# Earlier bucket padding from its own semaphore, and the final token sums split between the vector engine and GPSIMD

A Trainium2 kernel in raw Bass, reviewed for correctness before it was run.

## The reference

~~~python
import numpy as np
import jax
import jax.numpy as jnp
def _softmax(x, axis=-1):
    return jax.nn.softmax(x, axis=axis)
def _gelu(x):
    return jax.nn.gelu(x, approximate=True)
def _silu(x):
    return jax.nn.silu(x)
def _sigmoid(x):
    return jax.nn.sigmoid(x)
def _layernorm(x, axis=-1, eps=1e-05):
    m = jnp.mean(x, axis=axis, keepdims=True)
    v = jnp.var(x, axis=axis, keepdims=True)
    return (x - m) / jnp.sqrt(v + eps)
def _scatter_add(tgt, idx, src, axis=0):
    return tgt.at[idx].add(src)
def _segment_sum(src, seg, n):
    return jax.ops.segment_sum(src, seg, n)
kernel_name = 'mk_seq_preln_d1_jaxref_r8_6f34af'
def setup_inputs(seed: int=0):
    np.random.seed(seed)
    _w = jnp.asarray
    def _L0_attn_setup():
        import jax, jax.numpy as jnp
        import numpy as np
        B, T, D_IN = (8, 512, 256)
        D_HIDDEN = 256
        D_OUT = 256
        N_BLOCKS = 8
        R_MIN, R_MAX = (0.9, 0.999)
        INIT_IMAG = 0.1
        def _lecun(key, shape, fan_in):
            return (jax.random.normal(key, shape, dtype=jnp.float32) * np.sqrt(1.0 / fan_in)).astype(jnp.float32)
        def _block_diag_linear(x, W, b):
            h, i, j = W.shape
            xb = x.reshape(x.shape[0], x.shape[1], h, i)
            y = jnp.einsum('bthi,hij->bthj', xb, W) + b
            return y.reshape(y.shape[0], y.shape[1], h * j)
        def _linear_scan(a, x):
            def combine(l, r):
                al, bl = l
                ar, br = r
                return (al * ar, ar * bl + br)
            _, h = jax.lax.associative_scan(combine, (a, x), axis=1)
            return h
        def _reference_tuple_inner(x, W_in, b_in, W_gx, b_gx, W_ga, b_ga, a_real, a_imag, W_out, b_out):
            xh = x @ W_in + b_in
            gate_x = jax.nn.sigmoid(_block_diag_linear(xh, W_gx, b_gx))
            gate_a = jax.nn.sigmoid(_block_diag_linear(xh, W_ga, b_ga))
            log_a_re = -8.0 * gate_a * jax.nn.softplus(a_real)
            log_a_im = a_imag * gate_a
            a = jnp.exp(jax.lax.complex(log_a_re, log_a_im))
            a_sq = jnp.exp(jax.lax.complex(2.0 * log_a_re, 2.0 * log_a_im))
            xr, xi = jnp.split(xh, 2, axis=-1)
            xc = jax.lax.complex(xr, xi) * gate_x
            xc = jnp.sqrt(1.0 - a_sq) * xc
            h = _linear_scan(a, xc)
            h_m = jnp.concatenate([h.real, h.imag], axis=-1)
            out = h_m @ W_out + b_out
            h_last = h_m[:, -1]
            return (out, h_last)
        key = jax.random.key(seed)
        ks = jax.random.split(key, 12)
        dh2 = D_HIDDEN // 2
        bin_, bout = (dh2 // N_BLOCKS, None)
        blk_in = D_HIDDEN // N_BLOCKS
        blk_out = dh2 // N_BLOCKS
        u1 = jax.random.uniform(ks[8], (dh2,))
        a_r = 0.5 * jnp.log(u1 * (R_MAX ** 2 - R_MIN ** 2) + R_MIN ** 2 + 1e-08)
        a_real = jnp.log(jnp.exp(-a_r) - 1.0)
        u2 = jax.random.uniform(ks[9], (dh2,))
        a_imag = jnp.pi * INIT_IMAG * u2
        return {'x': jax.random.normal(ks[0], (B, T, D_IN), dtype=jnp.float32), 'W_in': _lecun(ks[1], (D_IN, D_HIDDEN), D_IN), 'b_in': jnp.zeros((D_HIDDEN,), jnp.float32), 'W_gx': _lecun(ks[2], (N_BLOCKS, blk_in, blk_out), blk_in), 'b_gx': _lecun(ks[3], (N_BLOCKS, blk_out), blk_in), 'W_ga': _lecun(ks[4], (N_BLOCKS, blk_in, blk_out), blk_in), 'b_ga': _lecun(ks[5], (N_BLOCKS, blk_out), blk_in), 'a_real': a_real, 'a_imag': a_imag, 'W_out': _lecun(ks[6], (D_HIDDEN, D_OUT), D_HIDDEN), 'b_out': jnp.zeros((D_OUT,), jnp.float32)}
    _L0_attn_in = _L0_attn_setup()
    def _L0_ffn_setup():
        import jax, jax.numpy as jnp
        import numpy as np
        B, S, DIM = (4, 64, 256)
        E, INTER = (32, 128)
        G, TOPK_G, TOPK = (8, 4, 6)
        ROUTE_SCALE = 2.5
        SHARED_INTER = 2 * INTER
        def _gate(xf, gate_w):
            scores = jax.nn.sigmoid(xf @ gate_w.T)
            gs = scores.reshape(-1, G, E // G)
            group_scores = gs.max(axis=-1)
            _, gidx = jax.lax.top_k(group_scores, TOPK_G)
            gmask = jnp.any(jnp.arange(G)[None, None, :] == gidx[:, :, None], axis=1)
            masked = jnp.where(gmask[:, :, None], gs, -jnp.inf).reshape(-1, E)
            _, idx = jax.lax.top_k(masked, TOPK)
            w = jnp.take_along_axis(scores, idx, axis=1)
            w = w / jnp.sum(w, axis=-1, keepdims=True) * ROUTE_SCALE
            return (w, idx)
        key = jax.random.key(seed)
        ks = jax.random.split(key, 8)
        sd = 0.02
        return {'x': jax.random.normal(ks[0], (B, S, DIM), jnp.float32), 'gate_w': jax.random.normal(ks[1], (E, DIM), jnp.float32) * sd, 'w11': jax.random.normal(ks[2], (E, INTER, DIM), jnp.float32) * sd, 'w33': jax.random.normal(ks[3], (E, INTER, DIM), jnp.float32) * sd, 'w22': jax.random.normal(ks[4], (E, DIM, INTER), jnp.float32) * sd, 'sw1': jax.random.normal(ks[5], (SHARED_INTER, DIM), jnp.float32) * sd, 'sw2': jax.random.normal(ks[6], (DIM, SHARED_INTER), jnp.float32) * sd, 'sw3': jax.random.normal(ks[7], (SHARED_INTER, DIM), jnp.float32) * sd}
    _L0_ffn_in = _L0_ffn_setup()
    _d = {'L0_attn_x': _L0_attn_in['x'], 'L0_attn_W_in': _L0_attn_in['W_in'], 'L0_attn_b_in': _L0_attn_in['b_in'], 'L0_attn_W_gx': _L0_attn_in['W_gx'], 'L0_attn_b_gx': _L0_attn_in['b_gx'], 'L0_attn_W_ga': _L0_attn_in['W_ga'], 'L0_attn_b_ga': _L0_attn_in['b_ga'], 'L0_attn_a_real': _L0_attn_in['a_real'], 'L0_attn_a_imag': _L0_attn_in['a_imag'], 'L0_attn_W_out': _L0_attn_in['W_out'], 'L0_attn_b_out': _L0_attn_in['b_out'], 'L0_ffn_gate_w': _L0_ffn_in['gate_w'], 'L0_ffn_w11': _L0_ffn_in['w11'], 'L0_ffn_w33': _L0_ffn_in['w33'], 'L0_ffn_w22': _L0_ffn_in['w22'], 'L0_ffn_sw1': _L0_ffn_in['sw1'], 'L0_ffn_sw2': _L0_ffn_in['sw2'], 'L0_ffn_sw3': _L0_ffn_in['sw3']}
    _x0 = _d['L0_attn_x']
    _d['L0_attn_x'] = jax.random.normal(jax.random.fold_in(jax.random.key(seed), 1), (4, 512, 256), dtype=_x0.dtype)
    del _x0
    return _d
def reference(L0_attn_x, L0_attn_W_in, L0_attn_b_in, L0_attn_W_gx, L0_attn_b_gx, L0_attn_W_ga, L0_attn_b_ga, L0_attn_a_real, L0_attn_a_imag, L0_attn_W_out, L0_attn_b_out, L0_ffn_gate_w, L0_ffn_w11, L0_ffn_w33, L0_ffn_w22, L0_ffn_sw1, L0_ffn_sw2, L0_ffn_sw3):
    def _L0_attn_ref(x, W_in, b_in, W_gx, b_gx, W_ga, b_ga, a_real, a_imag, W_out, b_out):
        import jax, jax.numpy as jnp
        import numpy as np
        B, T, D_IN = (8, 512, 256)
        D_HIDDEN = 256
        D_OUT = 256
        N_BLOCKS = 8
        R_MIN, R_MAX = (0.9, 0.999)
        INIT_IMAG = 0.1
        def _lecun(key, shape, fan_in):
            return (jax.random.normal(key, shape, dtype=jnp.float32) * np.sqrt(1.0 / fan_in)).astype(jnp.float32)
        def _block_diag_linear(x, W, b):
            h, i, j = W.shape
            xb = x.reshape(x.shape[0], x.shape[1], h, i)
            y = jnp.einsum('bthi,hij->bthj', xb, W) + b
            return y.reshape(y.shape[0], y.shape[1], h * j)
        def _linear_scan(a, x):
            def combine(l, r):
                al, bl = l
                ar, br = r
                return (al * ar, ar * bl + br)
            _, h = jax.lax.associative_scan(combine, (a, x), axis=1)
            return h
        def _reference_tuple_inner(x, W_in, b_in, W_gx, b_gx, W_ga, b_ga, a_real, a_imag, W_out, b_out):
            xh = x @ W_in + b_in
            gate_x = jax.nn.sigmoid(_block_diag_linear(xh, W_gx, b_gx))
            gate_a = jax.nn.sigmoid(_block_diag_linear(xh, W_ga, b_ga))
            log_a_re = -8.0 * gate_a * jax.nn.softplus(a_real)
            log_a_im = a_imag * gate_a
            a = jnp.exp(jax.lax.complex(log_a_re, log_a_im))
            a_sq = jnp.exp(jax.lax.complex(2.0 * log_a_re, 2.0 * log_a_im))
            xr, xi = jnp.split(xh, 2, axis=-1)
            xc = jax.lax.complex(xr, xi) * gate_x
            xc = jnp.sqrt(1.0 - a_sq) * xc
            h = _linear_scan(a, xc)
            h_m = jnp.concatenate([h.real, h.imag], axis=-1)
            out = h_m @ W_out + b_out
            h_last = h_m[:, -1]
            return (out, h_last)
        return _reference_tuple_inner(x, W_in, b_in, W_gx, b_gx, W_ga, b_ga, a_real, a_imag, W_out, b_out)[0]
    def _L0_ffn_ref(x, gate_w, w11, w33, w22, sw1, sw2, sw3):
        import jax, jax.numpy as jnp
        import numpy as np
        B, S, DIM = (4, 64, 256)
        E, INTER = (32, 128)
        G, TOPK_G, TOPK = (8, 4, 6)
        ROUTE_SCALE = 2.5
        SHARED_INTER = 2 * INTER
        def _gate(xf, gate_w):
            scores = jax.nn.sigmoid(xf @ gate_w.T)
            gs = scores.reshape(-1, G, E // G)
            group_scores = gs.max(axis=-1)
            _, gidx = jax.lax.top_k(group_scores, TOPK_G)
            gmask = jnp.any(jnp.arange(G)[None, None, :] == gidx[:, :, None], axis=1)
            masked = jnp.where(gmask[:, :, None], gs, -jnp.inf).reshape(-1, E)
            _, idx = jax.lax.top_k(masked, TOPK)
            w = jnp.take_along_axis(scores, idx, axis=1)
            w = w / jnp.sum(w, axis=-1, keepdims=True) * ROUTE_SCALE
            return (w, idx)
        xf = x.reshape(-1, DIM)
        T = xf.shape[0]
        w, idx = _gate(xf, gate_w)
        c = jnp.zeros((T, E), xf.dtype).at[jnp.arange(T)[:, None], idx].add(w)
        g = jnp.einsum('td,eid->tei', xf, w11)
        u = jnp.einsum('td,eid->tei', xf, w33)
        act = jax.nn.silu(g) * u
        y = jnp.einsum('tei,te,edi->td', act, c, w22)
        shared = jax.nn.silu(xf @ sw1.T) * (xf @ sw3.T) @ sw2.T
        return (y + shared).reshape(x.shape)
    x = L0_attn_x
    x = x + _L0_attn_ref(_layernorm(x, axis=-1), L0_attn_W_in, L0_attn_b_in, L0_attn_W_gx, L0_attn_b_gx, L0_attn_W_ga, L0_attn_b_ga, L0_attn_a_real, L0_attn_a_imag, L0_attn_W_out, L0_attn_b_out)
    x = x + _L0_ffn_ref(_layernorm(x, axis=-1), L0_ffn_gate_w, L0_ffn_w11, L0_ffn_w33, L0_ffn_w22, L0_ffn_sw1, L0_ffn_sw2, L0_ffn_sw3)
    return x
_drawn_inputs = setup_inputs
def setup_inputs(seed=0):
    import zlib
    import numpy as np
    out = dict(_drawn_inputs(seed))
    spreads = {'L0_attn_b_in': (0.0, 0.1), 'L0_attn_b_out': (0.0, 0.1)}
    factors = {'L0_ffn_gate_w': 6.17,
     'L0_ffn_w11': 5.616,
     'L0_ffn_w33': 5.533,
     'L0_ffn_w22': 5.537,
     'L0_ffn_sw1': 4.066,
     'L0_ffn_sw2': 4.069,
     'L0_ffn_sw3': 4.033}
    for name, (base, spread) in spreads.items():
        noise = np.random.default_rng([zlib.crc32(name.encode()), seed]).standard_normal(out[name].shape)
        drawn = base * np.exp(spread * noise) if base else spread * noise
        out[name] = jnp.asarray(drawn.astype(out[name].dtype))
    for name, factor in factors.items():
        out[name] = (out[name] * factor).astype(out[name].dtype)
    return out
~~~

## The kernel before

This version passed the check below.

Parts that the change does not touch are left out, as marked.

~~~python
import concourse.bass as bass
from concourse import mybir
from concourse.alu_op_type import AluOpType as ALU
from contextlib import ExitStack
import math
def preln_recurrence_moe(nc, x, chan, w_in, gate_bd, w_out, b_out, gate_wt, experts, sw13, sw2, out):
    f32 = mybir.dt.float32
    bf16 = mybir.dt.bfloat16
    i32 = mybir.dt.int32
    u32 = mybir.dt.uint32
    ACT = mybir.ActivationFunctionType
    X = mybir.AxisListType.X
    B, SEQ, D = x.shape
    N = B * SEQ
    P = 128
    KD = D // P
    TS = SEQ // P
    NT = N // P
    E, GRP, TOPG, TOPK = 32, 8, 4, 6
    PER = E // GRP
    ROUTE_SCALE = 2.5
    EPS = 1e-5
    CAP = N + P
    PADROW = E * CAP
    ROW = D + 2
    BLOCKS = N * TOPK // P + E
    EW = KD * 2 * P + D
    SHARED_BEFORE = B // 2
    NXS = 8
    NY = 4
    SKIP = 1 << 20
    MAGIC = 1.5 * 2.0 ** 23
    TWO_PI = 6.283185
    LN2H = 0.5 * math.log(2.0)
    xt_d = x.rearrange("b (t p) d -> b p t d", p=P)
    out_d = out.rearrange("b (t p) d -> (b t) p d", p=P)
    bucket = nc.dram_tensor("bucket_rows", (E * CAP + P, ROW), f32)
    choice = nc.dram_tensor("choice_rows", (N * TOPK, D), f32)
    bucket_ap = bucket.ap()
    choice_ap = choice.ap()
    choice_t = choice_ap.rearrange("(n p k) d -> n p (k d)", p=P, k=TOPK)
    ctx = ExitStack()
    with ctx:
        def sb(name, shape, dt=f32):
            return ctx.enter_context(nc.sbuf_tensor(name, shape, dt))
        def sem(name):
            return ctx.enter_context(nc.semaphore(name))
        W = sb("expert_weights", [P, E * EW])
        UNITS = 40
        EARLY = (E * EW - UNITS * SEQ) // EW
        base = E * EW - UNITS * SEQ
        def unit(u, k=1):
            return W[:, base + u * SEQ: base + (u + k) * SEQ]
        XH = [unit(0, 2), unit(2, 2)]
        SN = [unit(4, 2), unit(6, 2)]
        CS = [unit(8, 2), unit(10, 2)]
        GX = [unit(12), unit(13)]
        RHO = [unit(14), unit(15)]
        T = [unit(16 + i) for i in range(8)]
        XNT = unit(24, 2)
        FR = unit(26, 2)
        XN = unit(28, 2)
        AB = sb("turn_abs", [P, 2 * SEQ])
        GU = unit(30, 2)
        RHO2 = unit(32)
        E2 = unit(33)
        Q = unit(34)
        W1 = unit(35)
        ZR = unit(36)
        M2 = unit(37)
        SR = unit(38)
        RR = unit(39)
        resid = sb("resid", [P, NT, D])
        XN2T = sb("xn2_t", [P, B, KD, SEQ])
        PAYS = sb("payload", [P, 2 * TS, TOPK, ROW])
        PAY = [PAYS[:, 0:TS, :, :], PAYS[:, TS:2 * TS, :, :]]
        PADT = sb("pad_rows", [P, ROW])
# ... lines 78 to 91 left out
        iota_p = sb("iota_p", [P, 1])
        thr = sb("thr", [P, NT])
        cb0 = sb("bucket_base", [P, E])
        cb = sb("bucket_next", [P, E])
        cst = sb("consts", [P, 4])
        ch = sb("chan_derived", [P, 10])
# ... lines 98 to 123 left out
        zero_e = sb("zero_e", [P, E])
        cmpb = oh[:].rearrange("p q e -> p (q e)")[:, 0:E * NT].rearrange("p (e n) -> p e n", n=NT)
        tabf = sb("tabf", [P, 4])
        tabs = sb("tabs", [1, 2 * P + E], i32)
        at = [TS * TOPK * ROW]
        flat = PAYS[:, :, :, :].rearrange("p t k r -> p (t k r)")
        def over_payload(n, w):
            at[0] += n * w
            return flat[:, at[0] - n * w:at[0]].rearrange("p (n w) -> p n w", w=w)
        xs = over_payload(NXS, ROW)
        xT = over_payload(2, D)
# ... lines 135 to 139 left out
        NC = 2 * TS * TOPK * ROW // (TOPK * D)
        SHG = AB
        PS = ctx.enter_context(nc.psum_tensor("PS", [P, 8, 512], f32))
# ... lines 143 to 179 left out
        s_rstd2 = sem("ln2_rstd")
        s_pay = sem("ln2_rows")
        s_xn2p = sem("ln2_transposed_psum")
        s_xn2 = sem("ln2_transposed")
        s_lgp = sem("router_logits_psum")
        s_sc = sem("router_scores")
        s_memb = sem("membership")
        s_posp = sem("positions_psum")
        s_dest = sem("bucket_rows_known")
        s_rep = sem("ln2_rows_repeated")
        s_rowid = sem("output_row_ids")
        s_scat = [sem(f"rows_scattered{b}") for b in range(B)]
        s_tabf = sem("block_table_columns")
        s_tabp = sem("block_table_psum")
        s_tab = sem("block_table")
        s_padt = sem("padding_tile")
        s_pad = sem("padding_written")
        s_shgp = sem("shared_gate_up_psum")
        s_shs = sem("shared_silu")
        s_shh = sem("shared_hidden")
        s_shyp = sem("shared_out_psum")
        s_resid = sem("second_residual")
        s_xs = [sem(f"block_rows{i}") for i in range(NXS)]
        s_xtp = sem("block_transposed_psum")
        s_xt = sem("block_transposed")
        s_gup = sem("block_gate_up_psum")
        s_sg = sem("block_silu")
        s_hh = sem("block_hidden")
        s_hp = sem("hidden_transposed_psum")
        s_ht = sem("hidden_transposed")
        s_yp = sem("block_out_psum")
        s_y = sem("block_out")
        s_ys = [sem(f"block_scattered{i}") for i in range(NY)]
        s_cin = [sem(f"choices_loaded{i}") for i in range(NC)]
        s_fin = sem("token_summed")
        s_out = [sem(f"token_stored{i}") for i in range(4)]
        block = ctx.enter_context(nc.Block())
        class Chain:
            def __init__(self, eng, s):
                self.eng, self.s, self.n = eng, s, 0
            def add(self, ins):
                ins.then_inc(self.s, 1)
                self.n += 1
            def wait(self):
                self.eng.wait_ge(self.s, self.n)
        def at_least(eng, s, n):
            if n > 0:
                eng.wait_ge(s, n)
        def tiles(b):
            return slice(b * TS, (b + 1) * TS)
        def pad_buckets(eng, which):
            for e in which:
                row = eng.value_load(tabs[0:1, 2 * P + e:2 * P + e + 1], min_val=0, max_val=E * CAP)
                eng.dma_start(bucket_ap[bass.ds(row, P), :], PADT[:]).then_inc(s_pad, 16)
        @block.sync
        def _(sp):
            for b in range(B):
                sp.dma_start(resid[:, tiles(b), :], xt_d[b]).then_inc(s_x[b], 16)
                if b == 0:
                    sp.dma_start(w_in_s[:], w_in.rearrange("(k p) n -> p k n", p=P)).then_inc(s_win, 16)
            sp.dma_start(W[:, 0:EARLY * EW].rearrange("p (e w) -> p e w", w=EW), experts[:, 0:EARLY, :]).then_inc(s_wearly, 16)
            sp.dma_start(sw13_s[:], sw13).then_inc(s_shw, 16)
            sp.dma_start(sw2_s[:], sw2).then_inc(s_shw, 16)
            sp.wait_ge(s_padt, 3)
            sp.dma_start(bucket_ap[PADROW:PADROW + P, :], PADT[:]).then_inc(s_pad, 16)
            sp.wait_ge(s_outp, B)
            sp.wait_ge(s_prod, B)
            sp.wait_ge(s_zroot, B)
            sp.dma_start(W[:, EARLY * EW:].rearrange("p (e w) -> p e w", w=EW), experts[:, EARLY:, :]).then_inc(s_wlate, 16)
            sp.wait_ge(s_tab, 1)
            pad_buckets(sp, range(E // 2))
            sp.wait_ge(s_pad, 16 * (E + 1))
            for b in range(B):
                sp.wait_ge(s_scat[b], 16 * TS * TOPK)
            def load_block(j, slot, tail_rounds):
                if tail_rounds is not None:
                    sp.wait_ge(s_ys[slot % NY], tail_rounds)
                row = sp.value_load(tabs[0:1, bass.ds(j, 1)], min_val=0, max_val=E * CAP)
                sp.dma_start(xs[:, slot, :], bucket_ap[bass.ds(row, P), :]).then_inc(s_xs[slot], 16)
            for j in range(NXS):
                load_block(j, j, None)
            with sp.Fori(NXS, BLOCKS, NXS) as i:
                for u in range(NXS):
                    load_block(i + u, u, (i - NXS) * (16 // NY) + 16 * (u // NY + 1))
            for q in range(NY):
                sp.wait_ge(s_ys[q], 16 * (BLOCKS // NY))
            for n in range(NT):
                if n >= NC:
                    sp.wait_ge(s_fin, n - NC + 1)
                sp.dma_start(flat[:, (n % NC) * TOPK * D:(n % NC + 1) * TOPK * D], choice_t[n]).then_inc(s_cin[n % NC], 16)
        @block.gpsimd
        def _(pool):
            pch = Chain(pool, s_pool)
            pch.add(nc.gpsimd.memset(ident[:], 0.0))
            pch.add(nc.gpsimd.memset(tri[:], 1.0))
            pch.wait()
            nc.gpsimd.affine_select(out=ident[:], in_=ident[:], compare_op=ALU.not_equal, fill=1.0, base=0,
                                    pattern=[[-1, P]], channel_multiplier=1).then_inc(s_const, 1)
            nc.gpsimd.affine_select(out=tri[:], in_=tri[:], compare_op=ALU.is_gt, fill=0.0, base=0,
                                    pattern=[[1, P]], channel_multiplier=-1).then_inc(s_const, 1)
            nc.gpsimd.memset(ones[:], 1.0).then_inc(s_const, 1)
            nc.gpsimd.iota(iota_g[:], pattern=[[1, GRP]], base=0, channel_multiplier=0,
                           allow_small_or_imprecise_dtypes=True).then_inc(s_const, 1)
            nc.gpsimd.iota(iota_e[:], pattern=[[1, E]], base=0, channel_multiplier=0,
                           allow_small_or_imprecise_dtypes=True).then_inc(s_const, 1)
            nc.gpsimd.iota(iota_p[:], pattern=[[0, 1]], base=0, channel_multiplier=1,
                           allow_small_or_imprecise_dtypes=True).then_inc(s_const, 1)
            nc.gpsimd.iota(thr[:], pattern=[[P, NT]], base=0, channel_multiplier=0,
                           allow_small_or_imprecise_dtypes=True).then_inc(s_const, 1)
            nc.gpsimd.iota(cb0[:], pattern=[[CAP, E]], base=0, channel_multiplier=0,
                           allow_small_or_imprecise_dtypes=True).then_inc(s_const, 1)
            nc.gpsimd.memset(zero_e[:], 0.0).then_inc(s_const, 1)
            nc.gpsimd.memset(PADT[:, 0:D], 0.0).then_inc(s_padt, 1)
            nc.gpsimd.memset(PADT[:, D + 1:D + 2], 0.0).then_inc(s_padt, 1)
            nc.gpsimd.iota(PADT[:, D:D + 1].bitcast(i32), pattern=[[0, 1]], base=SKIP,
                           channel_multiplier=0).then_inc(s_padt, 1)
            pool.wait_ge(s_small, 48)
            for b in range(B):
                pool.wait_ge(s_xn, b + 1)
                nc.gpsimd.tensor_tensor(resid[:, tiles(b), :], resid[:, tiles(b), :],
                                        bout_s[:].unsqueeze(1).to_broadcast([P, TS, D]), ALU.add).then_inc(s_bout, 1)
            def row_ids(b):
                if b >= 2:
                    pool.wait_ge(s_scat[b - 2], 16 * TS * TOPK)
                nc.gpsimd.iota(PAY[b % 2].bitcast(i32)[:, :, :, D], pattern=[[P * TOPK, TS], [1, TOPK]], base=b * SEQ * TOPK,
                               channel_multiplier=TOPK).then_inc(s_rowid, 1)
            def scatter_rows(b):
                pool.wait_ge(s_rowid, b + 1)
                pool.wait_ge(s_rep, b + 1)
                pool.wait_ge(s_dest, b + 1)
                for t in range(TS):
                    for k in range(TOPK):
                        q = t * TOPK + k
                        nc.gpsimd.indirect_dma_start(
                            out=bucket_ap[:, :], out_offset=bass.IndirectOffsetOnAxis(ap=dest[:, b % 2, q:q + 1], axis=0),
                            in_=PAY[b % 2][:, t, k, :], in_offset=None).then_inc(s_scat[b], 16)
            row_ids(0)
            row_ids(1)
            scatter_rows(0)
            for b in range(1, B):
                scatter_rows(b)
                if b + 1 < B:
                    row_ids(b + 1)
            zero, last, last_row = (pool.alloc_register(n) for n in ("row_zero", "row_last", "row_bound"))
            pool.reg_mov(zero, 0)
            pool.reg_mov(last, N * TOPK - 1)
            def scatter(j, slot, ready):
                pool.wait_ge(s_y, ready)
                pool.reg_add(last_row, zero, last)
                nc.gpsimd.indirect_dma_start(
                    out=choice_ap[:, :], out_offset=bass.IndirectOffsetOnAxis(ap=xs_idx[:, slot, D:D + 1], axis=0),
                    in_=yy[:, slot % NY, :], in_offset=None,
                    bounds_check=last_row, oob_is_err=False).then_inc(s_ys[slot % NY], 16)
            with pool.Fori(0, BLOCKS, NXS) as i:
                for u in range(NXS):
                    scatter(i + u, u, i + u + 1)
        @block.scalar
        def _(act):
            ach = Chain(act, s_act)
            A = nc.scalar.activation
            tables = nc.scalar.preload_act_table_set
            EXP_LN, SILU = "natural_log_exp_and_others", "silu_and_others"
            def rstd(mv, rs, s_in, s_out, b):
                act.wait_ge(s_in, b + 1)
                ach.add(A(rs[:, b, 0, :], mv[:, b, :, 1], ACT.Ln, bias=cst[:, 2:3]))
                ach.wait()
                A(rs[:, b, 1, :], rs[:, b, 0, :], ACT.Exp, scale=-0.5).then_inc(s_out, 1)
            def rstd1(b):
                rstd(mv1, rs1, s_stats1, s_rstd1, b)
# ... lines 349 to 436 left out
            def silu(j, r):
                act.wait_ge(s_gup, j + 1)
                if not isinstance(j, int) or j >= 2:
                    act.wait_ge(s_hh, j - 1)
                A(sg[:, r, :], PS[:, 2 + r, 0:P], ACT.Silu).then_inc(s_sg, 1)
            def hidden_t(j, r):
                act.wait_ge(s_hp, j + 1)
                if not isinstance(j, int) or j >= 2:
                    act.wait_ge(s_yp, j - 1)
                A(hT[:, r, :], PS[:, 4 + r, 0:P], ACT.Copy).then_inc(s_ht, 1)
            def rows_t(j, r):
                act.wait_ge(s_xtp, j + 1)
                if not isinstance(j, int) or j >= 2:
                    act.wait_ge(s_gup, j - 1)
                A(xT[:, r, :], PS[:, r, 0:D], ACT.Copy).then_inc(s_xt, 1)
            tables(SILU)
            act.wait_ge(s_padt, 3)
            act.wait_ge(s_tab, 1)
            pad_buckets(act, range(E // 2, E))
            for b in range(SHARED_BEFORE):
                shared(b)
            def step(s, u):
                if not isinstance(s, int) or 2 <= s <= BLOCKS + 1:
                    silu(s - 2, u % 2)
                if not isinstance(s, int) or 3 <= s <= BLOCKS + 2:
                    hidden_t(s - 3, (u - 3) % 2)
                if not isinstance(s, int) or s < BLOCKS:
                    rows_t(s, u % 2)
            for s in range(NXS):
                step(s, s)
            with act.Fori(NXS, BLOCKS, NXS) as i:
                for u in range(NXS):
                    step(i + u, u)
            for s in range(BLOCKS, BLOCKS + 4):
                step(s, s)
            for b in range(SHARED_BEFORE, B):
                shared(b)
            for n in range(NT):
                act.wait_ge(s_fin, n + 1)
                act.dma_start(out_d[n], resid[:, n, :]).then_inc(s_out[n % 4], 16)
            for q in range(4):
                act.wait_ge(s_out[q], 16 * (NT // 4))
        @block.vector
        def _(dve):
            c = Chain(dve, s_dve)
            V = nc.vector
            TT, TSC, STT = V.tensor_tensor, V.tensor_scalar, V.scalar_tensor_tensor
            M, AD, SU = ALU.mult, ALU.add, ALU.subtract
            def stats(src, b, st, mv, s_out):
                for t in range(TS):
                    c.add(V.bn_stats(st[:, b, t, :], src[:, b * TS + t, :]))
# ... lines 488 to 491 left out
            def ln1_stats(b):
                dve.wait_ge(s_x[b], 16)
                stats(resid, b, st1, mv1, s_stats1)
            def ln1_rows(b):
                dve.wait_ge(s_rstd1, b + 1)
                at_least(dve, s_xntp, b)
                for t in range(TS):
                    ins = TSC(XN[:, t * D:(t + 1) * D], resid[:, b * TS + t, :], mv1[:, b, t, 0:1], rs1[:, b, 1, t:t + 1], SU, M)
                ins.then_inc(s_xn, 1)
            def turns(b):
                dve.wait_ge(s_gates, 2 * b + 2)
                at_least(dve, s_trig, b)
                c.add(V.tensor_tensor_scan(GU[:, SEQ:], GU[:, 0:SEQ], GU[:, 0:SEQ], 0.0, AD, ALU.bypass))
                c.wait()
                c.add(TSC(AB[:], GU, ch[:, 0:1], MAGIC, M, AD))
                c.wait()
                c.add(TSC(AB[:], AB[:], MAGIC, None, SU))
                c.wait()
                c.add(STT(FR, GU, ch[:, 0:1], AB[:], M, SU))
                c.wait()
                TSC(AB[:].bitcast(i32), FR.bitcast(i32), 0x7FFFFFFF, None, ALU.bitwise_and).then_inc(s_turn, 1)
            def z_parts(b):
                p = b % 2
# ... lines 515 to 521 left out
                dve.wait_ge(s_dve, c.n - 1)
                c.add(STT(ZR, W1, 1.0, RHO2, AD, SU))
                STT(M2, W1, 2.0, E2, M, AD).then_inc(s_m2, 1)
            def z_sum(b):
                dve.wait_ge(s_zabs, b + 1)
                c.wait()
                c.add(TT(M2, M2, ZR, AD))
                c.wait()
                TSC(M2, M2, 1e-30, None, ALU.max).then_inc(s_zt, 1)
            def gate_input(b):
                p = b % 2
# ... lines 533 to 545 left out
                dve.wait_ge(s_dve, c.n - 1)
                c.add(TT(T[2], T[2], T[3], AD))
                dve.wait_ge(s_dve, c.n - 1)
                c.add(TT(T[4], T[4], T[5], SU))
            def rotate_back(b):
# ... lines 551 to 557 left out
                dve.wait_ge(s_dve, c.n - 2)
                c.add(TT(T[0], T[0], T[1], AD))
                dve.wait_ge(s_dve, c.n - 1)
                c.add(TT(T[3], T[3], T[5], SU))
            def scan_rotate(b):
                p = b % 2
                s, co = SN[p][:, SEQ:], CS[p][:, SEQ:]
                c.wait()
                c.add(V.tensor_tensor_scan(T[6], RHO[p], T[0], 0.0, M, AD))
                c.add(V.tensor_tensor_scan(T[7], RHO[p], T[3], 0.0, M, AD))
                dve.wait_ge(s_dve, c.n - 1)
# ... lines 569 to 573 left out
            def residual1(b):
                dve.wait_ge(s_outp, b + 1)
                dve.wait_ge(s_bout, b + 1)
                TT(resid[:, tiles(b), :], resid[:, tiles(b), :],
                   PS[:, 6:8, :].rearrange("p a (c d) -> p (a c) d", d=D), AD).then_inc(s_x1, 1)
                dve.wait_ge(s_x1, b + 1)
                stats(resid, b, st2, mv2, s_stats2)
# ... lines 581 to 588 left out
            def choose(b):
# ... lines 590 to 605 left out
                c.wait()
                c.add(TSC(gmm[:], gmask[:], 1.0, None, SU))
                tg = TS * GRP
                c.add(TT(msk[:].rearrange("p t (g m) -> p (t g) m", m=PER), sc[:].rearrange("p t (g m) -> p (t g) m", m=PER),
                         gmask[:].rearrange("p t g -> p (t g)").unsqueeze(2).to_broadcast([P, tg, PER]), M))
                c.wait()
                c.add(TT(msk[:].rearrange("p t (g m) -> p (t g) m", m=PER), msk[:].rearrange("p t (g m) -> p (t g) m", m=PER),
                         gmm[:].rearrange("p t g -> p (t g)").unsqueeze(2).to_broadcast([P, tg, PER]), AD))
                c.wait()
                for t in range(TS):
                    c.add(V.max(ev[:, t, :], msk[:, t, :]))
                c.wait()
                for t in range(TS):
                    c.add(V.max_index(ei[:, t, :], ev[:, t, :], msk[:, t, :]))
                c.add(V.tensor_reduce(wsum[:, 0, :], ev[:, :, 0:TOPK], X, AD))
                c.wait()
                c.add(V.tensor_copy(eif[:], ei[:, :, 0:TOPK]))
# ... lines 623 to 630 left out
            def places(b):
                dve.wait_ge(s_posp, b + 1)
                if b == 0:
                    c.add(V.tensor_copy(cb[:], cb0[:]))
                c.wait()
                c.add(TT(dpos[:], PS[:, 3, 0:TS * E].rearrange("p (t e) -> p t e", e=E),
                         cb[:].unsqueeze(1).to_broadcast([P, TS, E]), AD))
                c.wait()
                c.add(TT(cb[:], cb[:], PS[:, 3, TS * E:TS * E + E], AD))
                for t in range(TS):
                    c.add(TT(oh[:, t * TOPK:(t + 1) * TOPK, :], oh[:, t * TOPK:(t + 1) * TOPK, :],
                             dpos[:, t, :].unsqueeze(1).to_broadcast([P, TOPK, E]), M))
                c.wait()
                c.add(V.tensor_reduce(destf[:], oh[:], X, AD))
                c.wait()
                V.tensor_copy(dest[:, b % 2, :], destf[:]).then_inc(s_dest, 1)
# ... lines 647 to 650 left out
            dve.wait_ge(s_chw, 16)
            TSC(ch[:, 3:4].bitcast(i32), chan_s[:, 4:5].bitcast(i32), 0x7FFFFFFF, None, ALU.bitwise_and).then_inc(s_spin, 1)
            TSC(ch[:, 0:1], chan_s[:, 5:6], 1.0 / (2 * math.pi), None, M)
            c.add(TSC(ch[:, 7:8], chan_s[:, 4:5], 0.0, None, ALU.max))
            ln1_stats(0)
            dve.wait_ge(s_spout, 1)
            c.add(TT(ch[:, 6:7], ch[:, 7:8], ch[:, 5:6], AD))
            c.wait()
            TSC(ch[:, 1:2], ch[:, 6:7], -8.0, None, M)
            TSC(ch[:, 2:3], ch[:, 6:7], -16.0, None, M).then_inc(s_chan, 1)
            ln1_stats(1)
            ln1_rows(0)
            ln1_stats(2)
            ln1_stats(3)
            dve.wait_ge(s_small, 48)
            TSC(w_out_n[:], w_out_s[:, 0, :], -1.0, None, M).then_inc(s_chan, 1)
            dve.wait_ge(s_const, 9)
            for stage, b in (
                    (ln1_rows, 1), (turns, 0), (ln1_rows, 2), (z_parts, 0), (z_sum, 0), (gate_input, 0),
                    (turns, 1), (rotate_back, 0), (scan_rotate, 0), (z_parts, 1), (z_sum, 1), (turns, 2), (residual1, 0),
                    (gate_input, 1), (ln1_rows, 3), (ln2_rows, 0), (rotate_back, 1), (scan_rotate, 1), (z_parts, 2), (choose, 0),
                    (z_sum, 2), (residual1, 1), (places, 0), (gate_input, 2), (ln2_rows, 1), (rotate_back, 2),
                    (scan_rotate, 2), (turns, 3), (choose, 1), (z_parts, 3), (places, 1), (z_sum, 3), (residual1, 2),
                    (gate_input, 3), (ln2_rows, 2), (rotate_back, 3), (scan_rotate, 3), (choose, 2),
                    (places, 2), (residual1, 3), (ln2_rows, 3), (choose, 3), (places, 3)):
                stage(b)
            CN, CBK, CUM, LE, TMP = 0, 1, 2, 3, 4
            c.add(TT(cnt[:, CN, :], cb[:], cb0[:], SU))
            c.wait()
            c.add(TT(cmpb, cnt[:, CN, :].unsqueeze(2).to_broadcast([P, E, NT]),
                     thr[:].unsqueeze(1).to_broadcast([P, E, NT]), ALU.is_gt))
            c.wait()
            c.add(V.tensor_reduce(cnt[:, CBK, :], cmpb, X, AD))
            c.wait()
            c.add(V.tensor_tensor_scan(cnt[:, CUM, :], cnt[:, CBK, :], zero_e[:], 0.0, AD, AD))
            c.wait()
            c.add(TSC(cnt[:, LE, :], cnt[:, CUM, :], iota_p[:, 0:1], None, ALU.is_le))
            c.wait()
            c.add(TT(cnt[:, TMP, :], cnt[:, LE, :], cnt[:, CBK, :], M))
            c.add(V.tensor_reduce(tabf[:, 0:1], cnt[:, LE, :], X, AD))
            c.wait()
            c.add(V.tensor_reduce(tabf[:, 1:2], cnt[:, TMP, :], X, AD))
            c.wait()
            c.add(TT(tabf[:, 1:2], iota_p[:], tabf[:, 1:2], SU))
            c.wait()
            c.add(TSC(tabf[:, 1:2], tabf[:, 1:2], float(P), None, M))
            c.wait()
            c.add(STT(tabf[:, 2:3], tabf[:, 0:1], float(CAP), tabf[:, 1:2], M, AD))
            c.wait()
            c.add(TSC(tabf[:, 2:3], tabf[:, 2:3], float(PADROW), None, ALU.min))
            c.add(TSC(tabf[:, 3:4], tabf[:, 0:1], float(E - 1), float(EW), ALU.min, M))
            c.wait()
            V.tensor_copy(tabs[0:1, 2 * P:2 * P + E], cb[0:1, :]).then_inc(s_tabf, 1)
            dve.wait_ge(s_tabp, 1)
            V.tensor_copy(tabs[0:1, 0:2 * P], PS[0:1, 0, 0:2 * P]).then_inc(s_tab, 1)
            def shared_hidden(b):
                dve.wait_ge(s_shs, b + 1)
                TT(SHG[:].rearrange("p (h n) -> p h n", h=KD), SHG[:].rearrange("p (h n) -> p h n", h=KD),
                   PS[:, 4:6, :], M).then_inc(s_shh, 1)
            def shared_out(b):
                dve.wait_ge(s_shyp, b + 1)
                TT(resid[:, tiles(b), :], resid[:, tiles(b), :],
                   PS[:, 6:8, :].rearrange("p a (c d) -> p (a c) d", d=D), AD).then_inc(s_resid, 1)
            for b in range(SHARED_BEFORE):
                shared_hidden(b)
                shared_out(b)
            def hidden(j, r, slot):
                dve.wait_ge(s_sg, j + 1)
                if not isinstance(j, int) or j >= 2:
                    dve.wait_ge(s_hp, j - 1)
                STT(hh[:, r, :], sg[:, r, :], xs[:, slot, D + 1:D + 2], PS[:, 2 + r, P:2 * P], M, M).then_inc(s_hh, 1)
            def block_out(j, r, slot, scattered):
                dve.wait_ge(s_yp, j + 1)
                if scattered is not None:
                    dve.wait_ge(s_ys[slot], scattered)
                V.tensor_copy(yy[:, slot, :], PS[:, 6 + r, 0:D]).then_inc(s_y, 1)
            def step(s, u):
                fixed = isinstance(s, int)
                if not fixed or 2 <= s <= BLOCKS + 1:
                    hidden(s - 2, u % 2, (u - 2) % NXS)
                if not fixed or 4 <= s:
                    j = s - 4
                    if fixed:
                        scattered = 16 * (j // NY) if j >= NY else None
                    else:
                        scattered = (s - u) * (16 // NY) + 16 * ((u - 4) // NY)
                    block_out(j, u % 2, (u - 4) % NY, scattered)
            for s in range(NXS):
                step(s, s)
            with dve.Fori(NXS, BLOCKS, NXS) as i:
                for u in range(NXS):
                    step(i + u, u)
            for s in range(BLOCKS, BLOCKS + 4):
                step(s, s)
            for n in range(NT):
                late = n // TS + SHARED_BEFORE
                if n % TS == 0 and late < B:
                    shared_hidden(late)
                if n % TS == TS - 1 and late < B:
                    shared_out(late)
                o = (n % NC) * TOPK * D
                dve.wait_ge(s_cin[n % NC], 16 * (n // NC + 1))
                c.add(TT(flat[:, o:o + 3 * D], flat[:, o:o + 3 * D], flat[:, o + 3 * D:o + 6 * D], AD))
                c.wait()
                c.add(TT(flat[:, o:o + D], flat[:, o:o + D], flat[:, o + D:o + 2 * D], AD))
                c.add(TT(flat[:, o + 2 * D:o + 3 * D], flat[:, o + 2 * D:o + 3 * D], resid[:, n, :], AD))
                c.wait()
                TT(resid[:, n, :], flat[:, o:o + D], flat[:, o + 2 * D:o + 3 * D], AD).then_inc(s_fin, 1)
        @block.tensor
        def _(pe):
            mm = nc.tensor.matmul
            def ln1_transpose(b):
                pe.wait_ge(s_xn, b + 1)
                at_least(pe, s_xnt, b)
                at_least(pe, s_xn2, b - 2)
                for t in range(TS):
                    for k in range(KD):
                        ins = nc.tensor.transpose(PS[:, k, t * P:(t + 1) * P], XN[:, t * D + k * P:t * D + (k + 1) * P], ident[:])
                ins.then_inc(s_xntp, 1)
            def project(b):
# ... lines 771 to 787 left out
            def ln2_transpose(b):
                pe.wait_ge(s_pay, b + 1)
                pe.wait_ge(s_xnt, min(b + 3, B))
                at_least(pe, s_xn2, b)
                for t in range(TS):
# ... lines 793 to 795 left out
            def logits(b):
                pe.wait_ge(s_xn2, b + 1)
                pe.wait_ge(s_xh, 2 * min(b + 3, B))
                at_least(pe, s_sc, b)
                for t in range(TS):
# ... lines 801 to 813 left out
            def positions(b):
                pe.wait_ge(s_memb, b + 1)
                at_least(pe, s_dest, b)
                for t in range(TS):
                    for v in range(t + 1):
                        mm(PS[:, 3, t * E:(t + 1) * E], (tri if v == t else ones)[:], memb[:, v, :], start=(v == 0), stop=(v == t))
                for v in range(TS):
                    ins = mm(PS[:, 3, TS * E:TS * E + E], ones[:], memb[:, v, :], start=(v == 0), stop=(v == TS - 1))
# ... lines 822 to 828 left out
            gate(0)
            project(1)
            gate(1)
            pe.wait_ge(s_const, 9)
            pe.wait_ge(s_small, 48)
            pe.wait_ge(s_chan, 2)
            for stage, b in (
                    (ln1_transpose, 2), (project, 2), (gate, 2), (out_project, 0), (ln2_transpose, 0), (logits, 0),
                    (out_project, 1), (ln1_transpose, 3), (positions, 0), (project, 3), (ln2_transpose, 1), (gate, 3), (logits, 1),
                    (out_project, 2), (positions, 1), (ln2_transpose, 2), (logits, 2),
                    (out_project, 3), (positions, 2), (ln2_transpose, 3), (logits, 3), (positions, 3)):
                stage(b)
            pe.wait_ge(s_tabf, 1)
            mm(PS[0:1, 0, 0:P], tabf[:, 2:3], ident[:], start=True, stop=True)
            mm(PS[0:1, 0, P:2 * P], tabf[:, 3:4], ident[:], start=True, stop=True).then_inc(s_tabp, 1)
            def shared(b):
                pe.wait_ge(s_dest, B)
                at_least(pe, s_shh, b)
                for h in range(KD):
                    for g in range(2):
                        for k in range(KD):
                            ins = mm(PS[:, 2 + 2 * g + h, :], sw13_s[:, k, g, h * P:(h + 1) * P], XN2T[:, b, k, :],
                                     start=(k == 0), stop=(k == KD - 1))
                ins.then_inc(s_shgp, 1)
                pe.wait_ge(s_shh, b + 1)
                at_least(pe, s_resid, b)
                for t in range(TS):
                    for h in range(KD):
# ... lines 857 to 860 left out
            for b in range(SHARED_BEFORE):
                shared(b)
            pe.wait_ge(s_resid, SHARED_BEFORE)
            pe.wait_ge(s_tab, 1)
            pe.wait_ge(s_wearly, 16)
            pe.wait_ge(s_wlate, 16)
            def expert_of(j):
                reg = pe.alloc_register()
                pe.reg_load(reg, tabs[0:1, bass.ds(j + P, 1)])
                return pe.snap(reg, donate=True, min_val=0, max_val=(E - 1) * EW)
            def rows_t(j, r, slot, loads):
                pe.wait_ge(s_xs[slot], loads)
# ... lines 873 to 884 left out
            def down(j, r, w):
                pe.wait_ge(s_ht, j + 1)
                if not isinstance(j, int) or j >= 2:
                    pe.wait_ge(s_y, j - 1)
                mm(PS[:, 6 + r, 0:D], hT[:, r, :], W[:, bass.ds(w + KD * 2 * P, D)], start=True, stop=True).then_inc(s_yp, 1)
            def step(s, u, at):
                fixed = isinstance(s, int)
                if not fixed or 2 <= s <= BLOCKS + 1:
                    gate_up(s - 2, u % 2, at[u] if u in at else expert_of(s - 2))
                if not fixed or 4 <= s:
                    down(s - 4, u % 2, at[u - 2] if u - 2 in at else expert_of(s - 4))
                if not fixed or 3 <= s <= BLOCKS + 2:
                    hidden_t(s - 3, (u - 3) % 2)
                if not fixed or s < BLOCKS:
                    loads = 16 * (s // NXS + 1) if fixed else (s - u) * (16 // NXS) + 16
                    rows_t(s, u % 2, u % NXS, loads)
                if not fixed or 1 <= s <= BLOCKS:
                    at[u + 1] = expert_of(s - 1)
            at = {}
# ... lines 904 to 915 left out
_LAUNCH = ["x", "chan", "w_in", "gate_bd", "w_out", "b_out", "gate_wt", "experts", "sw13", "sw2"]
def kernel(**inputs):
# ... lines 918 to 922 left out
    P = 128
    chan = _np.stack([a["L0_attn_b_in"][:P], a["L0_attn_b_in"][P:], a["L0_attn_b_gx"].reshape(P), a["L0_attn_b_ga"].reshape(P),
                      a["L0_attn_a_real"], a["L0_attn_a_imag"]], axis=1)
    E, F, D = a["L0_ffn_w11"].shape
    K = D // P
# ... lines 928 to 933 left out
    H, GI, GO = a["L0_attn_W_gx"].shape
# ... lines 935 to 945 left out
    for name in _LAUNCH:
        v = _np.ascontiguousarray(laid[name])
        arrays[f"in_{name}"] = v
        args.append(nc.dram_tensor(f"in_{name}", v.shape, _mybir.dt.from_np(v.dtype), kind="ExternalInput").ap())
    shape = a["L0_attn_x"].shape
    args.append(nc.dram_tensor("out_0", shape, _mybir.dt.float32, kind="ExternalOutput").ap())
# ... lines 952 to 955 left out
~~~

## The change

The bucket end rows are copied into `tabs` as soon as the last `places` stage is done and announced by `s_padrow`, so the sync and scalar queues can write padding rows without waiting for the block table. The 32 padding writes are split 12 to the scalar queue and 20 to the sync queue. In the closing phase every fourth token tile is summed on GPSIMD through a shared helper, `sum_rows`, with its own completion semaphore `s_fin_pool`. This takes a quarter of the final additions off the vector engine.

~~~diff
--- before.py
+++ after.py
@@ -25,8 +25,9 @@
     ROW = D + 2
     BLOCKS = N * TOPK // P + E
     EW = KD * 2 * P + D
     SHARED_BEFORE = B // 2
+    ACT_PADS = 12
     NXS = 8
     NY = 4
     SKIP = 1 << 20
     MAGIC = 1.5 * 2.0 ** 23
@@ -188,8 +189,9 @@
         s_dest = sem("bucket_rows_known")
         s_rep = sem("ln2_rows_repeated")
         s_rowid = sem("output_row_ids")
         s_scat = [sem(f"rows_scattered{b}") for b in range(B)]
+        s_padrow = sem("padding_rows_known")
         s_tabf = sem("block_table_columns")
         s_tabp = sem("block_table_psum")
         s_tab = sem("block_table")
         s_padt = sem("padding_tile")
@@ -210,9 +212,10 @@
         s_yp = sem("block_out_psum")
         s_y = sem("block_out")
         s_ys = [sem(f"block_scattered{i}") for i in range(NY)]
         s_cin = [sem(f"choices_loaded{i}") for i in range(NC)]
-        s_fin = sem("token_summed")
+        s_fin = sem("token_tile_summed")
+        s_fin_pool = sem("token_tile_summed_pool")
         s_out = [sem(f"token_stored{i}") for i in range(4)]
         block = ctx.enter_context(nc.Block())
         class Chain:
             def __init__(self, eng, s):
@@ -230,8 +233,25 @@
         def pad_buckets(eng, which):
             for e in which:
                 row = eng.value_load(tabs[0:1, 2 * P + e:2 * P + e + 1], min_val=0, max_val=E * CAP)
                 eng.dma_start(bucket_ap[bass.ds(row, P), :], PADT[:]).then_inc(s_pad, 16)
+        def pool_sums(n):
+            return n % 4 == 3
+        def summed(eng, n):
+            if pool_sums(n):
+                eng.wait_ge(s_fin_pool, n // 4 + 1)
+            else:
+                eng.wait_ge(s_fin, n - n // 4 + 1)
+        def sum_rows(eng, api, chain, n):
+            add, o = api.tensor_tensor, (n % NC) * TOPK * D
+            eng.wait_ge(s_cin[n % NC], 16 * (n // NC + 1))
+            chain.add(add(flat[:, o:o + 3 * D], flat[:, o:o + 3 * D], flat[:, o + 3 * D:o + 6 * D], ALU.add))
+            chain.wait()
+            chain.add(add(flat[:, o:o + D], flat[:, o:o + D], flat[:, o + D:o + 2 * D], ALU.add))
+            chain.add(add(flat[:, o + 2 * D:o + 3 * D], flat[:, o + 2 * D:o + 3 * D], resid[:, n, :], ALU.add))
+            chain.wait()
+            add(resid[:, n, :], flat[:, o:o + D], flat[:, o + 2 * D:o + 3 * D],
+                ALU.add).then_inc(s_fin_pool if pool_sums(n) else s_fin, 1)
         @block.sync
         def _(sp):
             for b in range(B):
                 sp.dma_start(resid[:, tiles(b), :], xt_d[b]).then_inc(s_x[b], 16)
@@ -245,10 +265,11 @@
             sp.wait_ge(s_outp, B)
             sp.wait_ge(s_prod, B)
             sp.wait_ge(s_zroot, B)
             sp.dma_start(W[:, EARLY * EW:].rearrange("p (e w) -> p e w", w=EW), experts[:, EARLY:, :]).then_inc(s_wlate, 16)
+            sp.wait_ge(s_padrow, 1)
+            pad_buckets(sp, range(ACT_PADS, E))
             sp.wait_ge(s_tab, 1)
-            pad_buckets(sp, range(E // 2))
             sp.wait_ge(s_pad, 16 * (E + 1))
             for b in range(B):
                 sp.wait_ge(s_scat[b], 16 * TS * TOPK)
             def load_block(j, slot, tail_rounds):
@@ -264,9 +285,9 @@
             for q in range(NY):
                 sp.wait_ge(s_ys[q], 16 * (BLOCKS // NY))
             for n in range(NT):
                 if n >= NC:
-                    sp.wait_ge(s_fin, n - NC + 1)
+                    summed(sp, n - NC)
                 sp.dma_start(flat[:, (n % NC) * TOPK * D:(n % NC + 1) * TOPK * D], choice_t[n]).then_inc(s_cin[n % NC], 16)
         @block.gpsimd
         def _(pool):
             pch = Chain(pool, s_pool)
@@ -332,8 +353,12 @@
                     bounds_check=last_row, oob_is_err=False).then_inc(s_ys[slot % NY], 16)
             with pool.Fori(0, BLOCKS, NXS) as i:
                 for u in range(NXS):
                     scatter(i + u, u, i + u + 1)
+            for n in range(NT):
+                if pool_sums(n):
+                    pool.wait_ge(s_resid, n // TS + 1)
+                    sum_rows(pool, nc.gpsimd, pch, n)
         @block.scalar
         def _(act):
             ach = Chain(act, s_act)
             A = nc.scalar.activation
@@ -450,10 +475,10 @@
                     act.wait_ge(s_gup, j - 1)
                 A(xT[:, r, :], PS[:, r, 0:D], ACT.Copy).then_inc(s_xt, 1)
             tables(SILU)
             act.wait_ge(s_padt, 3)
-            act.wait_ge(s_tab, 1)
-            pad_buckets(act, range(E // 2, E))
+            act.wait_ge(s_padrow, 1)
+            pad_buckets(act, range(ACT_PADS))
             for b in range(SHARED_BEFORE):
                 shared(b)
             def step(s, u):
                 if not isinstance(s, int) or 2 <= s <= BLOCKS + 1:
@@ -471,9 +496,9 @@
                 step(s, s)
             for b in range(SHARED_BEFORE, B):
                 shared(b)
             for n in range(NT):
-                act.wait_ge(s_fin, n + 1)
+                summed(act, n)
                 act.dma_start(out_d[n], resid[:, n, :]).then_inc(s_out[n % 4], 16)
             for q in range(4):
                 act.wait_ge(s_out[q], 16 * (NT // 4))
         @block.vector
@@ -674,8 +699,10 @@
                     (gate_input, 3), (ln2_rows, 2), (rotate_back, 3), (scan_rotate, 3), (choose, 2),
                     (places, 2), (residual1, 3), (ln2_rows, 3), (choose, 3), (places, 3)):
                 stage(b)
             CN, CBK, CUM, LE, TMP = 0, 1, 2, 3, 4
+            c.wait()
+            V.tensor_copy(tabs[0:1, 2 * P:2 * P + E], cb[0:1, :]).then_inc(s_padrow, 1)
             c.add(TT(cnt[:, CN, :], cb[:], cb0[:], SU))
             c.wait()
             c.add(TT(cmpb, cnt[:, CN, :].unsqueeze(2).to_broadcast([P, E, NT]),
                      thr[:].unsqueeze(1).to_broadcast([P, E, NT]), ALU.is_gt))
@@ -696,12 +723,10 @@
             c.add(TSC(tabf[:, 1:2], tabf[:, 1:2], float(P), None, M))
             c.wait()
             c.add(STT(tabf[:, 2:3], tabf[:, 0:1], float(CAP), tabf[:, 1:2], M, AD))
             c.wait()
-            c.add(TSC(tabf[:, 2:3], tabf[:, 2:3], float(PADROW), None, ALU.min))
-            c.add(TSC(tabf[:, 3:4], tabf[:, 0:1], float(E - 1), float(EW), ALU.min, M))
-            c.wait()
-            V.tensor_copy(tabs[0:1, 2 * P:2 * P + E], cb[0:1, :]).then_inc(s_tabf, 1)
+            TSC(tabf[:, 2:3], tabf[:, 2:3], float(PADROW), None, ALU.min).then_inc(s_tabf, 1)
+            TSC(tabf[:, 3:4], tabf[:, 0:1], float(E - 1), float(EW), ALU.min, M).then_inc(s_tabf, 1)
             dve.wait_ge(s_tabp, 1)
             V.tensor_copy(tabs[0:1, 0:2 * P], PS[0:1, 0, 0:2 * P]).then_inc(s_tab, 1)
             def shared_hidden(b):
                 dve.wait_ge(s_shs, b + 1)
@@ -745,18 +770,12 @@
             for n in range(NT):
                 late = n // TS + SHARED_BEFORE
                 if n % TS == 0 and late < B:
                     shared_hidden(late)
+                if not pool_sums(n):
+                    sum_rows(dve, V, c, n)
                 if n % TS == TS - 1 and late < B:
                     shared_out(late)
-                o = (n % NC) * TOPK * D
-                dve.wait_ge(s_cin[n % NC], 16 * (n // NC + 1))
-                c.add(TT(flat[:, o:o + 3 * D], flat[:, o:o + 3 * D], flat[:, o + 3 * D:o + 6 * D], AD))
-                c.wait()
-                c.add(TT(flat[:, o:o + D], flat[:, o:o + D], flat[:, o + D:o + 2 * D], AD))
-                c.add(TT(flat[:, o + 2 * D:o + 3 * D], flat[:, o + 2 * D:o + 3 * D], resid[:, n, :], AD))
-                c.wait()
-                TT(resid[:, n, :], flat[:, o:o + D], flat[:, o + 2 * D:o + 3 * D], AD).then_inc(s_fin, 1)
         @block.tensor
         def _(pe):
             mm = nc.tensor.matmul
             def ln1_transpose(b):
@@ -837,9 +856,9 @@
                     (out_project, 1), (ln1_transpose, 3), (positions, 0), (project, 3), (ln2_transpose, 1), (gate, 3), (logits, 1),
                     (out_project, 2), (positions, 1), (ln2_transpose, 2), (logits, 2),
                     (out_project, 3), (positions, 2), (ln2_transpose, 3), (logits, 3), (positions, 3)):
                 stage(b)
-            pe.wait_ge(s_tabf, 1)
+            pe.wait_ge(s_tabf, 2)
             mm(PS[0:1, 0, 0:P], tabf[:, 2:3], ident[:], start=True, stop=True)
             mm(PS[0:1, 0, P:2 * P], tabf[:, 3:4], ident[:], start=True, stop=True).then_inc(s_tabp, 1)
             def shared(b):
                 pe.wait_ge(s_dest, B)
~~~

## The check

The check is the build for the chip, then a run in the instruction-level simulator with its race detector on. The run must end, and the outputs must be finite and agree with the reference within bounds. The ways it can end:

A. it passes
B. a data race: two accesses to the same memory (SBUF, PSUM or DRAM) that nothing orders, a PSUM bank conflict among them
C. a semaphore race: a wait that different increments can meet, or an increment or clear that is not ordered with a wait and can change what the wait sees
D. deadlock or hang: instructions wait on each other for ever, whether the build finds the cycle, the simulator stops, or the run times out
E. NaN or inf turns up in an output or on the way
F. wrong values: finite, but they differ from the reference by more than the check allows
G. a read of memory that was never written or still holds another tile's data, or an access out of bounds
H. the build refuses the kernel: no space, an operand or instruction that the hardware rules do not allow, or a check of the builder such as low-precision accumulation
I. the chip stops the program with an error

## The review, before the run

Sizes: B=4, TS=4, NT=16, E=32, CAP=2176, BLOCKS=128. `NC` = 12384 // 1536 = 8.

**Completion counts of the final sums.** GPSIMD takes n = 3, 7, 11, 15; DVE takes the other twelve.
- For a DVE tile, `summed` waits `s_fin >= n - n // 4 + 1`. That gives 1, 2, 3 for n=0..2, then 4, 5, 6 for n=4..6, then 7 for n=8. This is each tile's rank among the DVE tiles.
- For a GPSIMD tile it waits `n // 4 + 1`, so 1 to 4, again the exact rank.
- SP reloads n=8..15 after `summed(sp, n - NC)`. Slot 3 is reloaded after `s_fin_pool >= 1` and slot 7 after `>= 2`.

**`flat` slots.** `s_cin[3]` reaches 16 from n=3 and 32 from n=11. The second load is issued only after GPSIMD passed the first wait and finished, so no increments mix. The first loads still follow the full `s_ys` waits, so `xs` and the other buffers over the payload are dead. GPSIMD inherits that order through `s_cin`.

**`resid` across engines.** This is the new cross-engine hazard. GPSIMD reads tile n, last written by DVE `shared_out(n // TS)`. The line `pool.wait_ge(s_resid, n // TS + 1)` asks for 1, 2, 3, 4, and `shared_out(b)` makes the count b+1. For n=11 that means `shared_out(2)`, issued at DVE's n=3; for n=15 it means `shared_out(3)`, issued at n=7. The stores on ACT wait for the matching semaphore.

**DVE order.** `shared_out` now follows the sum in the loop body, but it runs only at n%4==3, where DVE has no sum. Tile 8 is read after several `chain.wait()` calls that follow `shared_out(2)`. Tile 12 is read likewise after `shared_out(3)`.

**GPSIMD chain.** `pch.n` is 2 after the two memsets, and only this chain increments `s_pool`. The first add makes 3 and is waited on. The next two make 5 and are waited on before the last add. The Trainium skill's GPSIMD Engine Reference says program order does not order the Q7 cores. Every dependent pair here has a semaphore wait, and lanes stay on their own partitions anyway. The operands are fp32 SBUF, with no PSUM.

**Deadlock.** GPSIMD n=11 needs SP's load 11, which needs GPSIMD n=3. It also needs `shared_out(2)`, which needs DVE n=0..2 and the late `shared` work on ACT and PE. ACT issues that work before its stores. There is no cycle.

**Padding.** `cb` is final after `(places, 3)`, and `c.wait()` precedes the copy. SP and ACT read `tabs[256 + e]` while DVE may still write `tabs[0:256]`; the bytes are disjoint. The increments of `s_pad` are 1 + 20 + 12 = 33, matching `16 * (E + 1)`. Block loads still wait for `s_tab`, `s_pad` and every `s_scat`.

Padding may overlap the last scatters, as it could before, because `s_tab` never waited for `s_scat[3]`. Rows `cb[e]` to `cb[e]+127` lie past every scattered row and end within CAP, so nothing collides.

**ACT losing its `s_tab` wait.** `shared(0)` writes `SHG`, which is `AB`. PE's `pe.wait_ge(s_dest, B)` still places its matmuls after `turns` and `places`, and ACT needs those matmuls. ACT may now read banks 2 and 3 while DVE reads bank 0, which are different banks.

**`tabf`.** The two last operations write columns 2 and 3 and depend only on columns already waited for. PE waits `s_tabf >= 2`, which covers both.

**Build.** There are two more semaphores. SP has four more `value_load` calls, each with a short-lived value. The addition order of the sums is unchanged, so the numerics are too.

The place that deserves least trust is the GPSIMD tail: its `resid` read against `shared_out`, and the reuse of slots 3 and 7. Both are closed by the lines above.

Chances: A 91%, B 3%, C 1%, D 1%, E 0.5%, F 1%, G 0.5%, H 1.5%, I 0.5%.

Forecast: A

## The result

The version passed the check.

## Which parts matter

Each of these was run through the same check:

- the change without its part at lines 336 to 455 (from `@block.scalar`) of the kernel before: failed with a data race ("RaceCondition: Single-core race (core 0) / WRITE(bucket_rows) without proper synchronization with prior op WRITE(bucket_rows) that updates padding_written to 96, but this WRITE only waited on padding_written >= 0. Both are SDMA packets (numbered per (queue, engine) ring, over the whole run, in the order their producers registered them): prior is packets on HWDGE queue of SP (qSPDynamicHW) engines 0,1,2,3,4,5,6,7,8,9,10,11,12,13,14,15 (#14 on engine 0); current is packets on HWDGE queue of Activation (qActDynamicHW) engines 0,1,2,3,4,5,6,7,8,9,10,11,12,13")
- the change without its part at lines 700 to 841 (from `c.add(TSC(tabf[:, 2:3], tabf[:, 2:3], float(PADROW), None, ALU.min))`) of the kernel before: failed with a data race ("RaceCondition: Single-core race (core 0) / WRITE(tabs) without proper synchronization with prior op READ(tabs) which is SP_sequencer instruction #20, but this WRITE is only synchronized with SP_sequencer instructions through #13. / Prior Instruction I-68 :  SP TensorLoad wait:S[padding_rows_known]>=1 out=[R[SP_tmp_load_tabs_67]] in=[dt.int32@tabs_set+268:[[288, 1], [1, 1]]] ")

## Why

**Who writes which padding rows.** SP runs `pad_buckets(sp, range(ACT_PADS, E))`, buckets 12 to 31, and ACT runs `pad_buckets(act, range(ACT_PADS))`, buckets 0 to 11. The ranges do not meet, so two unordered queues never write the same rows of `bucket_rows`. With SP's row at `PADROW` the increments of `s_pad` are 1 + 20 + 12 = 33, which `sp.wait_ge(s_pad, 16 * (E + 1))` needs in full before any block is loaded.

The first run with a part left out decides this place. By its line numbers the part holds ACT's new range and also the GPSIMD sums. With ACT back at 16 to 31, both queues padded those buckets. The message names SP's write that brings `padding_written` to 96. Counting `PADROW` first, then buckets 12, 13, 14, 15, 16, that is bucket 16, ACT's first. The total would have been 37 increments and buckets 0 to 11 would have had no padding.

**One writer for the bucket ends in `tabs`.** The copy into `tabs[0:1, 2 * P:2 * P + E]` now stands before the block table arithmetic and increments `s_padrow`. The old copy at the end is deleted. SP and ACT may read these words at any time after `s_padrow`, so nothing may write them again without waiting for those reads.

The second run decides this. Its line range puts the late copy back, along with the old DVE sums and PE's old wait. The late write then hit SP's load of `tabs_set+268`, which is 256 + 12, the first bucket SP pads. The write carried the same values, but it was still unordered with the read. DVE's remaining later write, `V.tensor_copy(tabs[0:1, 0:2 * P], PS[0:1, 0, 0:2 * P])`, covers other bytes.

**The source `cb`.** In `places`, the `c.wait()` before `V.tensor_reduce(destf[:], oh[:], X, AD)` already covers the last update of `cb`. The new `c.wait()` before the copy repeats that guarantee.

**`tabf`.** Columns 2 and 3 each raise `s_tabf`, and PE has `pe.wait_ge(s_tabf, 2)`. A wait for 1 would have been met by column 2 alone, leaving the read of column 3 unordered. That slip alone was not run.

**The split sums.** GPSIMD reads `resid` tiles that DVE's `shared_out` wrote. `pool.wait_ge(s_resid, n // TS + 1)` asks for 1, 2, 3, 4 at n = 3, 7, 11, 15, exactly the count after the `shared_out` of that batch. Without it, n = 11 and n = 15 would have no semaphore between GPSIMD and `shared_out(2)` or `shared_out(3)`. Not run.

Each completion semaphore has one incrementing engine. `summed` gives each tile its rank on its own engine: `n - n // 4 + 1` for DVE and `n // 4 + 1` for GPSIMD. A single shared count would not say which engine had finished, so SP could reload a `flat` slot still in use. Not run.

**Slot reuse and order.** SP's second load of slot 3 waits for `s_fin_pool >= 1`, so `s_cin[3]` steps from 16 to 32 only after GPSIMD has used the first load. Moving `shared_out(late)` below the sum changes nothing, because it fires at n = 3 and 7, where DVE has no sum.

**What the evidence does not settle.** Neither run isolates the `s_resid` wait, the two-semaphore scheme or the `tabf` count. Both left-out parts were bundles, and only the first failure was reported. No timing is shown, so any gain is unmeasured.

## On a chip

The pass says nothing about speed: the Trainium skill's page on SBUF states that a VectorE instruction with two SBUF inputs contends with a GPSIMD instruction that reads SBUF, and the split sums put such adds on both engines at once. Whether the shared port eats the gain is open, since no timing or chip run is shown.

## The review in hindsight

The forecast was right. The steps that decided it were the comparison of each `summed` threshold with the tile's rank on its engine, the match of `n // TS + 1` with the count `shared_out` leaves, and the count "The increments of `s_pad` are 1 + 20 + 12 = 33".

The two places that the runs showed to be load-bearing were passed quickly. "the bytes are disjoint" considers only DVE's later write to `tabs[0:256]`. That the reads are safe also needs the old copy into `tabs[256:288]` to be gone, and the review never says so; with that copy kept, the run failed. The 33 was counted, but it was not stated that SP's and ACT's ranges share no bucket, though `range(ACT_PADS, E)` and `range(ACT_PADS)` show it.

Least trust went to the GPSIMD tail, which neither run isolated. These are gaps in the argument, not errors.

## What to carry to other kernels

When a value is published earlier under a new semaphore, check that the old publication is gone: a second write of the same values still races with readers released by the first unless it is ordered after their reads. When work is re-split between two queues, check both range edges together, since changing one side alone can make both write the same rows, leave other rows unwritten and alter the increment total. Where several DMAs in flight together share a semaphore, wait for the full total, as an intermediate count does not say which of them has landed.
